# A change to a kernel

A Trainium2 kernel in Tile. Each change is traced through the code before it is run; then its result is given, and at the end why.

## The kernel

This version passes the check below.

~~~python
from contextlib import ExitStack
import concourse.bass as bass
import concourse.tile as tile
from concourse import mybir
from concourse._compat import with_exitstack
F32 = mybir.dt.float32
BF16 = mybir.dt.bfloat16
F32R = mybir.dt.float32r
U32 = mybir.dt.uint32
I32 = mybir.dt.int32
AF = mybir.ActivationFunctionType
ALU = mybir.AluOpType
P = 128
TB = 512
TOP_K = 2
SCALING = 2.0
PIECE = 2
DEPTH = 2
WARM = 30
AHEAD = 3
LOAD_AHEAD = 7
@with_exitstack
def moe_then_lora(ctx: ExitStack, tc: tile.TileContext, xT, cond, skill, shared, wbT, bias,
                  As, BsT, outT):
    nc = tc.nc
    C, NT = xT.shape
    B, E = cond.shape
    NC = C // P
    CW = 3 * C
    PW = PIECE * CW
    NPC = skill.shape[0] // (E * P)
    NI = NPC * PIECE
    R = P // E
    S = NT // B
    T = S // TB
    const = ctx.enter_context(tc.tile_pool(name="const", bufs=1))
    rawp = ctx.enter_context(tc.tile_pool(name="rawp", bufs=4))
    wp = ctx.enter_context(tc.tile_pool(name="wp", bufs=7))
    xs = ctx.enter_context(tc.tile_pool(name="xs", bufs=4))
    xr = ctx.enter_context(tc.tile_pool(name="xr", bufs=2))
    work = ctx.enter_context(tc.tile_pool(name="work", bufs=4))
    resp = ctx.enter_context(tc.tile_pool(name="resp", bufs=4))
    post = ctx.enter_context(tc.tile_pool(name="post", bufs=2))
    ps_gu = ctx.enter_context(tc.tile_pool(name="ps_gu", bufs=2, space=bass.MemoryType.PSUM))
    ps_y = ctx.enter_context(tc.tile_pool(name="ps_y", bufs=2, space=bass.MemoryType.PSUM))
    def xview(n0):
        return xT[:, n0:n0 + TB].rearrange("(c p) n -> p c n", p=P)
    logits = const.tile([P, B, E], F32, name="logits")
    nc.gpsimd.dma_start(out=logits, in_=bass.AP(cond.tensor, 0, [[0, P], [E, B], [1, E]]))
    row = const.tile([P, NPC], I32, name="row")
    nc.gpsimd.iota(row, pattern=[[1, NPC]], base=0, channel_multiplier=NPC)
    gate_w, at = [], []
    def router():
        for b in range(B):
            top = const.tile([P, 8], F32, name=f"top{b}")
            nc.vector.max(out=top, in_=logits[:, b, :])
            sel = const.tile([P, 8], U32, name=f"sel{b}")
            nc.vector.max_index(out=sel, in_max=top, in_values=logits[:, b, :])
            rows = []
            for k in range(TOP_K):
                a = const.tile([P, NPC], I32, name=f"at{b}{k}")
                nc.vector.scalar_tensor_tensor(
                    a, sel[:, k:k + 1].to_broadcast([P, NPC]), float(P * NPC), row, ALU.mult, ALU.add
                )
                rows.append(a)
            at.append(rows)
            gap = const.tile([P, 1], F32, name=f"gap{b}")
            nc.vector.tensor_tensor(gap, top[:, 1:2], top[:, 0:1], ALU.subtract)
            ex = const.tile([P, 1], F32, name=f"ex{b}")
            nc.scalar.activation(ex, gap, AF.Exp)
            den = const.tile([P, 1], F32, name=f"den{b}")
            nc.vector.tensor_scalar(den, ex, 1.0, None, ALU.add)
            gw = const.tile([P, TOP_K], F32, name=f"gw{b}")
            nc.vector.reciprocal(gw[:, 0:1], den)
            nc.vector.tensor_tensor(gw[:, 1:2], ex, gw[:, 0:1], ALU.mult)
            gate_w.append(gw)
    def split(pool, src, shape, name, **kw):
        hi = pool.tile(shape, F32R, name=f"{name}_hi", **kw)
        nc.vector.tensor_copy(hi, src)
        lo = pool.tile(shape, F32R, name=f"{name}_lo", **kw)
        nc.vector.tensor_tensor(lo, src, hi.bitcast(F32), ALU.subtract)
        return hi, lo
    raw_x, x_split = {}, {}
    def load_x(blk, cs=range(NC)):
        if blk not in raw_x:
            raw_x[blk] = xr.tile([P, NC, TB], F32, name="x_raw")
        for c in cs:
            nc.sync.dma_start(
                out=raw_x[blk][:, c, :], in_=xT[c * P:(c + 1) * P, blk * TB:(blk + 1) * TB]
            )
    def split_x(blk, cs=range(NC)):
        if blk not in x_split:
            x_split[blk] = tuple(xs.tile([P, NC, TB], F32R, name=n) for n in ("x_hi", "x_lo"))
        hi, lo = x_split[blk]
        for c in cs:
            nc.vector.tensor_copy(hi[:, c, :], raw_x[blk][:, c, :])
            nc.vector.tensor_tensor(
                lo[:, c, :], raw_x[blk][:, c, :], hi[:, c, :].bitcast(F32), ALU.subtract
            )
    chunks = [(b, s, ic) for b in range(B) for s in range(1 + TOP_K) for ic in range(NI)]
    raw_w, w_split = {}, {}
    def load_first(cols):
        if 0 not in raw_w:
            raw = rawp.tile([P, PIECE, CW], F32, name="w_raw")
            raw_w["first"] = raw.rearrange("p i w -> p (i w)")
            for i in range(PIECE):
                raw_w[i] = raw[:, i, :]
        nc.sync.dma_start(out=raw_w["first"][:, cols], in_=shared[0:P, cols])
    def split_first(cols, lo_eng):
        if 0 not in w_split:
            w_split[0] = tuple(wp.tile([P, CW], F32R, name=n) for n in ("w_hi", "w_lo"))
        hi, lo = w_split[0]
        nc.scalar.copy(hi[:, cols], raw_w[0][:, cols])
        lo_eng.tensor_tensor(lo[:, cols], raw_w[0][:, cols], hi[:, cols].bitcast(F32), ALU.subtract)
    def load_w(j):
        b, s, ic = chunks[j]
        q = ic // PIECE
        raw = rawp.tile([P, PIECE, CW], F32, name="w_raw")
        flat = raw.rearrange("p i w -> p (i w)")
        if s == 0:
            nc.sync.dma_start(out=flat, in_=shared[q * P:(q + 1) * P, :])
        else:
            nc.gpsimd.indirect_dma_start(
                out=flat, out_offset=None, in_=skill,
                in_offset=bass.IndirectOffsetOnAxis(ap=at[b][s - 1][:, q:q + 1], axis=0),
                bounds_check=E * P * NPC - 1,
            )
        for i in range(PIECE):
            raw_w[j + i] = raw[:, i, :]
    def split_w_hi(j):
        w_split[j] = tuple(wp.tile([P, CW], F32R, name=n) for n in ("w_hi", "w_lo"))
        nc.vector.tensor_copy(w_split[j][0], raw_w[j])
    def split_w_lo(j):
        hi, lo = w_split[j]
        nc.vector.tensor_tensor(lo, raw_w[j], hi.bitcast(F32), ALU.subtract)
    weff = []
    def load_lora():
        As_sb = const.tile([P, C], F32, name="As_sb")
        nc.sync.dma_start(out=As_sb, in_=As)
        BsT_sb = const.tile([P, C], F32, name="BsT_sb")
        nc.sync.dma_start(out=BsT_sb, in_=BsT)
        wbT_sb = const.tile([P, NC, C], F32, name="wbT_sb")
        nc.sync.dma_start(out=wbT_sb, in_=wbT.rearrange("(c p) o -> p c o", p=P))
        bias_sb = const.tile([P, NC], F32, name="bias_sb")
        nc.sync.dma_start(out=bias_sb, in_=bias.rearrange("(c p) -> p c", p=P))
        mix = const.tile([P, B], F32, name="mix")
        for e in range(E):
            nc.sync.dma_start(
                out=mix[e * R:(e + 1) * R, :], in_=bass.AP(cond.tensor, e, [[0, R], [E, B]])
            )
        return As_sb, BsT_sb, wbT_sb, bias_sb, mix
    def make_weff(As_sb, BsT_sb, wbT_sb, mix):
        As_split = split(const, As_sb, [P, C], "As")
        for b in range(B):
            sb = post.tile([P, C], F32, name="sb")
            nc.vector.tensor_scalar(sb, BsT_sb, mix[:, b:b + 1], SCALING, ALU.mult, ALU.mult)
            sb_split = split(post, sb, [P, C], "sb")
            wps = ps_gu.tile([P, NC, C], F32, name="wps", tag="g")
            for c in range(NC):
                product(wps[:, c, :], [
                    (cut(As_split, slice(None), slice(c * P, (c + 1) * P)), sb_split)
                ])
            we = post.tile([P, NC, C], F32, name="we")
            nc.vector.tensor_tensor(we, wps, wbT_sb, ALU.add)
            weff.append(split(const, we, [P, NC, C], f"we{b}"))
    def product(ps, terms):
        n = 0
        for (lh, ll), (rh, rl) in terms:
            for l, r in ((lh, rh), (lh, rl), (ll, rh)):
                nc.tensor.matmul(ps, lhsT=l, rhs=r, start=(n == 0), stop=(n == 3 * len(terms) - 1))
                n += 1
    def cut(pair, *idx):
        return tuple(t[idx] for t in pair)
    y_ps = {}
    def gate_up(j, blk, between):
        b, s, ic = chunks[j]
        out = []
        for h, tag in enumerate(("g", "u")):
            ps = ps_gu.tile([P, TB], F32, name=tag, tag=tag)
            product(ps, [
                (cut(w_split[j], slice(None), slice((h * NC + c) * P, (h * NC + c + 1) * P)),
                 cut(x_split[blk], slice(None), c, slice(None)))
                for c in range(NC)
            ])
            out.append(ps)
        g, u = out
        ge = work.tile([P, TB], F32, name="ge")
        nc.scalar.activation(ge, g, AF.Gelu_apprx_tanh)
        act = work.tile([P, TB], F32, name="act")
        if s == 0:
            nc.vector.tensor_tensor(act, ge, u, ALU.mult)
        else:
            nc.vector.scalar_tensor_tensor(act, ge, gate_w[b][:, s - 1:s], u, ALU.mult, ALU.mult)
        hi = work.tile([P, TB], F32R, name="act_hi")
        nc.scalar.copy(hi, act)
        between()
        lo = work.tile([P, TB], F32R, name="act_lo")
        nc.vector.tensor_tensor(lo, act, hi.bitcast(F32), ALU.subtract)
        return hi, lo
    xa_split = {}
    xa_full = {}
    def down(j, blk, act):
        b, s, ic = chunks[j]
        first, last = s == 0 and ic == 0, s == TOP_K and ic == NI - 1
        if first:
            y_ps[blk] = ps_y.tile([P, NC, TB], F32, name="y")
        y = y_ps[blk]
        (dh, dl), (ah, al) = w_split[j], act
        for n, (d, a) in enumerate(((dh, ah), (dl, ah), (dh, al))):
            for c in range(NC):
                o = 2 * C + c * P
                nc.tensor.matmul(
                    y[:, c, :], lhsT=d[:, o:o + P], rhs=a,
                    start=first and n == 0, stop=last and n == 2,
                )
        if last:
            xf = xr.tile([P, NC, TB], F32, name="x_res")
            nc.sync.dma_start(out=xf, in_=xview(blk * TB))
            xa = post.tile([P, NC, TB], F32, name="xa")
            hi = post.tile([P, NC, TB], F32R, name="xa_hi")
            lo = post.tile([P, NC, TB], F32R, name="xa_lo")
            for c in range(NC):
                nc.vector.tensor_tensor(xa[:, c, :], y[:, c, :], xf[:, c, :], ALU.add)
                nc.scalar.copy(hi[:, c, :], xa[:, c, :])
                nc.vector.tensor_tensor(lo[:, c, :], xa[:, c, :], hi[:, c, :].bitcast(F32), ALU.subtract)
            xa_full[blk], xa_split[blk] = xa, (hi, lo)
    def lora(blk, bias_sb, halves=1):
        b = blk // T
        for w in (bass.ts(i, TB // halves) for i in range(halves)):
            for oc in range(NC):
                o = ps_gu.tile([P, TB], F32, name="o", tag=("g", "u")[oc % 2])
                product(o[:, w], [
                    (cut(weff[b], slice(None), c, slice(oc * P, (oc + 1) * P)),
                     cut(xa_split[blk], slice(None), c, w))
                    for c in range(NC)
                ])
                res = resp.tile([P, TB], F32, name="res")
                nc.vector.scalar_tensor_tensor(
                    res[:, w], o[:, w], bias_sb[:, oc:oc + 1], xa_full[blk][:, oc, w], ALU.add, ALU.add
                )
                nc.sync.dma_start(
                    out=outT[oc * P:(oc + 1) * P, blk * TB:(blk + 1) * TB][:, w], in_=res[:, w]
                )
    cold = const.tile([P, P], BF16, name="cold")
    nc.vector.memset(cold, 0.0)
    warm = ps_gu.tile([P, P], F32, name="warm", tag="g")
    for _ in range(WARM):
        nc.tensor.matmul(warm, lhsT=cold, rhs=cold, start=True, stop=True)
    gate, up, dn = (slice(i * C, (i + 1) * C) for i in range(3))
    load_x(0, [0])
    load_first(gate)
    load_x(0, [1])
    load_first(up)
    load_x(1)
    load_first(dn)
    load_first(slice(CW, PW))
    for j in range(PIECE, 3 * PIECE, PIECE):
        load_w(j)
    loaded = 3 * PIECE
    split_x(0, [0])
    split_first(gate, nc.gpsimd)
    split_x(0, [1])
    split_first(up, nc.gpsimd)
    router()
    split_x(1)
    split_first(dn, nc.gpsimd)
    lora_in = load_lora()
    bias_sb = lora_in[3]
    steps = [(j, b, s, ic, t) for j, (b, s, ic) in enumerate(chunks) for t in range(T)]
    late, late_lora, todo = [], [], []
    split_w_hi(1)
    todo.append((split_w_lo, 1))
    done = 2
    for j, b, s, ic, t in steps:
        while done < len(chunks) and done <= j + AHEAD:
            todo += [(split_w_hi, done), (split_w_lo, done)]
            done += 1
        if loaded < len(chunks) and loaded <= j + LOAD_AHEAD:
            load_w(loaded)
            loaded += PIECE
        if s == TOP_K and b + 1 < B and t == 0 and ic < T:
            load_x((b + 1) * T + ic)
        if s == TOP_K and b + 1 < B and t == 0 and NC <= ic < NC + T:
            todo += [(split_x, (b + 1) * T + ic - NC)]
        def between():
            if todo:
                f, at = todo.pop(0)
                f(at)
        blk = b * T + t
        act = gate_up(j, blk, between)
        while len(todo) > 2:
            between()
        if len(late) == DEPTH:
            down(*late.pop(0))
        late.append((j, blk, act))
        if late_lora and ic * T + t >= DEPTH and s == 0:
            lora(late_lora.pop(0), bias_sb)
        if (b, s, ic, t) == (0, 0, 4, 0):
            make_weff(lora_in[0], lora_in[1], lora_in[2], lora_in[4])
        if s == TOP_K and ic == NI - 1:
            late_lora.append(blk)
    while late:
        down(*late.pop(0))
    while late_lora:
        lora(late_lora.pop(0), bias_sb, 1 if late_lora else 2)
    last = {}
    for ins in nc.cur_bb.bb.instructions:
        if ins.engine in last:
            tc.add_manual_dep(
                ins, last[ins.engine],
                mybir.DependencyInfo(mybir.DependencyClass.NoSync, mybir.DependencyReason.DATA),
                reason="order",
            )
        last[ins.engine] = ins.name
def kernel(x, cond_8, L0_cond_skill_gate, L0_cond_skill_up, L0_cond_skill_down,
           L0_cond_shared_gate, L0_cond_shared_up, L0_cond_shared_down,
           L1_cond_W_base, L1_cond_b_base, L1_cond_As, L1_cond_Bs):
    import numpy as np
    import concourse.bacc as bacc
    from concourse.bass_utils import run_bass_kernel_spmd
    B, S, C = x.shape
    E, _, I = L0_cond_skill_gate.shape
    NC, NI = C // P, I // P
    NPC = NI // PIECE
    def mlp(gate, up, down):
        a = np.stack([np.asarray(gate), np.asarray(up)], axis=1).reshape(-1, 2, NC, P, NI, P)
        a = a.transpose(0, 3, 4, 1, 2, 5).reshape(-1, P, NI, 2 * C)
        d = np.asarray(down).reshape(-1, NI, P, C).transpose(0, 2, 1, 3)
        return np.concatenate([a, d], axis=3).reshape(-1, P, NPC, PIECE * 3 * C)
    arrays = {
        "xT": np.ascontiguousarray(np.asarray(x).reshape(B * S, C).T),
        "cond": np.ascontiguousarray(cond_8),
        "skill": np.ascontiguousarray(
            mlp(L0_cond_skill_gate, L0_cond_skill_up, L0_cond_skill_down)
        ).reshape(E * P * NPC, -1),
        "shared": np.ascontiguousarray(
            mlp(np.asarray(L0_cond_shared_gate)[None], np.asarray(L0_cond_shared_up)[None],
                np.asarray(L0_cond_shared_down)[None])[0].transpose(1, 0, 2)
        ).reshape(NPC * P, -1),
        "wbT": np.ascontiguousarray(np.asarray(L1_cond_W_base).T),
        "bias": np.ascontiguousarray(L1_cond_b_base),
        "As": np.ascontiguousarray(L1_cond_As).reshape(-1, C),
        "BsT": np.ascontiguousarray(np.asarray(L1_cond_Bs).transpose(0, 2, 1)).reshape(-1, C),
    }
    nc = bacc.Bacc("TRN2", target_bir_lowering=False, num_devices=1)
    args = [
        nc.dram_tensor(f"in_{n}", a.shape, mybir.dt.from_np(a.dtype), kind="ExternalInput").ap()
        for n, a in arrays.items()
    ]
    args.append(nc.dram_tensor("outT", (C, B * S), F32, kind="ExternalOutput").ap())
    with tile.TileContext(nc) as tc:
        moe_then_lora(tc, *args)
    r = run_bass_kernel_spmd(nc, [{f"in_{n}": a for n, a in arrays.items()}], core_ids=[0])
    return np.ascontiguousarray(r.results[0]["outT"].T).reshape(B, S, C)
~~~

## The check

Each version is built for the chip and then run in the instruction-level simulator with its race detector on. The run must end, and the outputs must be finite and agree with the reference within bounds. A version can fail by a data race, a semaphore race, a deadlock, NaN or inf, wrong values, a read of memory that it has not written, or a refusal by the build. The simulator fills memory that was never written with NaN and refuses most reads of bytes that still belong to an earlier tile. Tile gives a tile its slot at its first write; tiles of one tag take their slots in the order in which the code first writes them, while other ready work may be reordered; a deadlock over slots is found when the kernel is built.

## Change 1, to the kernel above

~~~diff
--- before.py
+++ after.py
@@ -49,31 +49,31 @@
     nc.gpsimd.dma_start(out=logits, in_=bass.AP(cond.tensor, 0, [[0, P], [E, B], [1, E]]))
     row = const.tile([P, NPC], I32, name="row")
     nc.gpsimd.iota(row, pattern=[[1, NPC]], base=0, channel_multiplier=NPC)
-    gate_w, at = [], []
-    def router():
+    top = const.tile([P, B, 8], F32, name="top")
+    gap = const.tile([P, B], F32, name="gap")
+    ex = const.tile([P, B], F32, name="ex")
+    sel = const.tile([P, B, 8], U32, name="sel")
+    at = const.tile([P, B, TOP_K, NPC], I32, name="at")
+    den = const.tile([P, B], F32, name="den")
+    gate_w = const.tile([P, TOP_K, B], F32, name="gate_w")
+    def router_max():
         for b in range(B):
-            top = const.tile([P, 8], F32, name=f"top{b}")
-            nc.vector.max(out=top, in_=logits[:, b, :])
-            sel = const.tile([P, 8], U32, name=f"sel{b}")
-            nc.vector.max_index(out=sel, in_max=top, in_values=logits[:, b, :])
-            rows = []
-            for k in range(TOP_K):
-                a = const.tile([P, NPC], I32, name=f"at{b}{k}")
-                nc.vector.scalar_tensor_tensor(
-                    a, sel[:, k:k + 1].to_broadcast([P, NPC]), float(P * NPC), row, ALU.mult, ALU.add
-                )
-                rows.append(a)
-            at.append(rows)
-            gap = const.tile([P, 1], F32, name=f"gap{b}")
-            nc.vector.tensor_tensor(gap, top[:, 1:2], top[:, 0:1], ALU.subtract)
-            ex = const.tile([P, 1], F32, name=f"ex{b}")
-            nc.scalar.activation(ex, gap, AF.Exp)
-            den = const.tile([P, 1], F32, name=f"den{b}")
-            nc.vector.tensor_scalar(den, ex, 1.0, None, ALU.add)
-            gw = const.tile([P, TOP_K], F32, name=f"gw{b}")
-            nc.vector.reciprocal(gw[:, 0:1], den)
-            nc.vector.tensor_tensor(gw[:, 1:2], ex, gw[:, 0:1], ALU.mult)
-            gate_w.append(gw)
+            nc.vector.max(out=top[:, b, :], in_=logits[:, b, :])
+    def router_exp():
+        nc.vector.tensor_tensor(gap, top[:, :, 1], top[:, :, 0], ALU.subtract)
+        nc.scalar.activation(ex, gap, AF.Exp)
+    def router_index():
+        for b in range(B):
+            nc.vector.max_index(out=sel[:, b, :], in_max=top[:, b, :], in_values=logits[:, b, :])
+        for b in range(B):
+            nc.vector.scalar_tensor_tensor(
+                at[:, b], sel[:, b, 0:TOP_K].unsqueeze(2).to_broadcast([P, TOP_K, NPC]), float(P * NPC),
+                row.unsqueeze(1).to_broadcast([P, TOP_K, NPC]), ALU.mult, ALU.add,
+            )
+    def router_weights():
+        nc.vector.tensor_scalar(den, ex, 1.0, None, ALU.add)
+        nc.vector.reciprocal(gate_w[:, 0, :], den)
+        nc.vector.tensor_tensor(gate_w[:, 1, :], ex, gate_w[:, 0, :], ALU.mult)
     def split(pool, src, shape, name, **kw):
         hi = pool.tile(shape, F32R, name=f"{name}_hi", **kw)
         nc.vector.tensor_copy(hi, src)
@@ -122,7 +122,7 @@
         else:
             nc.gpsimd.indirect_dma_start(
                 out=flat, out_offset=None, in_=skill,
-                in_offset=bass.IndirectOffsetOnAxis(ap=at[b][s - 1][:, q:q + 1], axis=0),
+                in_offset=bass.IndirectOffsetOnAxis(ap=at[:, b, s - 1, q:q + 1], axis=0),
                 bounds_check=E * P * NPC - 1,
             )
         for i in range(PIECE):
@@ -149,20 +149,23 @@
                 out=mix[e * R:(e + 1) * R, :], in_=bass.AP(cond.tensor, e, [[0, R], [E, B]])
             )
         return As_sb, BsT_sb, wbT_sb, bias_sb, mix
-    def make_weff(As_sb, BsT_sb, wbT_sb, mix):
-        As_split = split(const, As_sb, [P, C], "As")
-        for b in range(B):
-            sb = post.tile([P, C], F32, name="sb")
-            nc.vector.tensor_scalar(sb, BsT_sb, mix[:, b:b + 1], SCALING, ALU.mult, ALU.mult)
-            sb_split = split(post, sb, [P, C], "sb")
-            wps = ps_gu.tile([P, NC, C], F32, name="wps", tag="g")
-            for c in range(NC):
-                product(wps[:, c, :], [
-                    (cut(As_split, slice(None), slice(c * P, (c + 1) * P)), sb_split)
-                ])
-            we = post.tile([P, NC, C], F32, name="we")
-            nc.vector.tensor_tensor(we, wps, wbT_sb, ALU.add)
-            weff.append(split(const, we, [P, NC, C], f"we{b}"))
+    lora_w = {}
+    def weff_split(b):
+        if b == 0:
+            lora_w["As"] = split(const, As_sb, [P, C], "As")
+        sb = post.tile([P, C], F32, name="sb")
+        nc.vector.tensor_scalar(sb, BsT_sb, mix[:, b:b + 1], SCALING, ALU.mult, ALU.mult)
+        lora_w["sb", b] = split(const, sb, [P, C], f"sb{b}")
+    def weff_mix(b):
+        lora_w["ps", b] = wps = ps_gu.tile([P, NC, C], F32, name="wps", tag="g")
+        for c in range(NC):
+            product(wps[:, c, :], [
+                (cut(lora_w["As"], slice(None), slice(c * P, (c + 1) * P)), lora_w["sb", b])
+            ])
+    def weff_add(b):
+        we = post.tile([P, NC, C], F32, name="we")
+        nc.vector.tensor_tensor(we, lora_w["ps", b], wbT_sb, ALU.add)
+        weff.append(split(const, we, [P, NC, C], f"we{b}"))
     def product(ps, terms):
         n = 0
         for (lh, ll), (rh, rl) in terms:
@@ -190,7 +193,7 @@
         if s == 0:
             nc.vector.tensor_tensor(act, ge, u, ALU.mult)
         else:
-            nc.vector.scalar_tensor_tensor(act, ge, gate_w[b][:, s - 1:s], u, ALU.mult, ALU.mult)
+            nc.vector.scalar_tensor_tensor(act, ge, gate_w[:, s - 1, b:b + 1], u, ALU.mult, ALU.mult)
         hi = work.tile([P, TB], F32R, name="act_hi")
         nc.scalar.copy(hi, act)
         between()
@@ -222,6 +225,7 @@
             for c in range(NC):
                 nc.vector.tensor_tensor(xa[:, c, :], y[:, c, :], xf[:, c, :], ALU.add)
                 nc.scalar.copy(hi[:, c, :], xa[:, c, :])
+            for c in range(NC):
                 nc.vector.tensor_tensor(lo[:, c, :], xa[:, c, :], hi[:, c, :].bitcast(F32), ALU.subtract)
             xa_full[blk], xa_split[blk] = xa, (hi, lo)
     def lora(blk, bias_sb, halves=1):
@@ -258,15 +262,16 @@
         load_w(j)
     loaded = 3 * PIECE
     split_x(0, [0])
+    router_max()
     split_first(gate, nc.gpsimd)
     split_x(0, [1])
     split_first(up, nc.gpsimd)
-    router()
+    router_exp()
     split_x(1)
     split_first(dn, nc.gpsimd)
-    lora_in = load_lora()
-    bias_sb = lora_in[3]
-    steps = [(j, b, s, ic, t) for j, (b, s, ic) in enumerate(chunks) for t in range(T)]
+    As_sb, BsT_sb, wbT_sb, bias_sb, mix = load_lora()
+    steps = [(j, *chunks[j], t) for j in range(len(chunks)) for t in range(T)]
+    steps[-2 * T:] = sorted(steps[-2 * T:], key=lambda step: step[-1])
     late, late_lora, todo = [], [], []
     split_w_hi(1)
     todo.append((split_w_lo, 1))
@@ -295,8 +300,16 @@
         late.append((j, blk, act))
         if late_lora and ic * T + t >= DEPTH and s == 0:
             lora(late_lora.pop(0), bias_sb)
-        if (b, s, ic, t) == (0, 0, 4, 0):
-            make_weff(lora_in[0], lora_in[1], lora_in[2], lora_in[4])
+        if (b, s, t) == (0, 0, 0):
+            if ic == 0:
+                router_index()
+            if ic == 1:
+                router_weights()
+            if 3 <= ic < 3 + B:
+                todo.append((weff_split, ic - 3))
+            if 4 <= ic < 4 + B:
+                weff_mix(ic - 4)
+                todo.append((weff_add, ic - 4))
         if s == TOP_K and ic == NI - 1:
             late_lora.append(blk)
     while late:
~~~

### Trace

1. The hunks in order.
- Router: the per-`b` tiles become batched `const` tiles `top [P,B,8]`, `gap`, `ex`, `den [P,B]`, `sel [P,B,8]`, `at [P,B,2,NPC]`, `gate_w [P,2,B]`, in four functions.
- `load_w`: the gather index is now `at[:, b, s - 1, q:q + 1]`.
- `make_weff` becomes `weff_split`, `weff_mix`, `weff_add`; the `sb` split moves to `const`; `wps` keeps PSUM tag "g".
- `gate_up`: the scalar is `gate_w[:, s - 1, b:b + 1]`.
- `down`: the `lo` writes move to a second loop.
- Driver: router calls are spread out, the last `2 * T` steps are sorted by `t`, and the weff pieces are placed at `ic` 3 and up, partly through `todo`.

2. Sizes. The shapes are not printed. `load_x(0, [0])`, `load_x(0, [1])` suggest NC = 2, C = 256; `load_x(1)` suggests T = 2; the name's "r4" does not fit R = P // E = 16 for E = 8, so padding or another meaning is unseen. The passing code needs `ic == 4`, and NI = NPC * 2 is even, so NI >= 6. B is not printed. With NC = 2, `y` takes 2 banks × 2 bufs and "g", "u" take 2 + 2 banks, 8 in all, unchanged by the diff.

3. Router values. `top` is written by `router_max()` after the `logits` DMA and read in `router_exp()`. `gap = top[:, :, 1] - top[:, :, 0]` per `b`, fp32 with step 8, both inputs starting at partition 0. `gate_w[:, 0, :] = 1/(1 + ex)` and `gate_w[:, 1, :] = ex * gate_w[:, 0, :]`, so `gate_w[:, s - 1, b:b + 1]` is a [P, 1] fp32 operand holding the old `gw[:, s - 1:s]`. `at[:, b, k, q] = sel[b, k] * P * NPC + row[q]`, small integers, exact in fp32. Its operands have two free dims with a zero step each, and all partitions come from dim 0. Whether the builder takes `unsqueeze` and a two-free-dim `scalar_tensor_tensor` the Trainium skill does not say; this stays an open risk.

4. Is `at` read before `router_index()` writes it? The write is traced at the end of step (j = 0, t = 0). Before the loop, `load_w(2)` and `load_w(4)` have `s == 0` for NI >= 6. In step (0, 0), `loaded = 6 <= 0 + 7`, so `load_w(6)` is traced before `router_index()`. With NI >= 8, chunk 6 has `s == 0` and reads `shared`. With NI = 6, chunk 6 is `s == 1` and would read unwritten `at`. The next load, `load_w(8)`, needs `8 <= j + 7`, so j = 1, after the write. The place closes for NI >= 8, and only the unprinted value 6 would open it. The local `f, at = todo.pop(0)` is bound inside `between` and leaves the tile name alone. `gate_w` is written at `ic == 1` and first read at `s == 1`, j = NI.

5. The `todo` queue around the weff pieces, T = 2. At j = 0, t = 0 the queue holds lo1, hi2, lo2, hi3, lo3; `between` pops one and the `while len(todo) > 2` pops two, leaving [hi3, lo3]. At t = 1 one pops: [lo3]. At j = 1: [lo3, hi4, lo4] → [hi4, lo4] → [lo4]. The same repeats at j = 2, leaving [lo5].
- j = 3, t = 0: [hi6, lo6], then ws0 is appended. t = 1: `between` pops hi6, leaving [lo6, ws0].
- j = 4, t = 0: [lo6, ws0, hi7, lo7]; `between` pops lo6, the `while` pops ws0, leaving [hi7, lo7]. Then ws1 is appended (B >= 2), `weff_mix(0)` runs, wa0 is appended.
So `lora_w["As"]` and `lora_w["sb", 0]` exist and are written before `weff_mix(0)` reads them.
- j = 4, t = 1: [hi7, lo7, ws1, wa0]; `between` pops hi7, the `while` pops lo7, leaving [ws1, wa0].
- j = 5, t = 0: [ws1, wa0, hi8, lo8]; `between` pops ws1, the `while` pops wa0. Then `weff_mix(1)` finds its key.

6. The "g" slots. `weff_add(0)`, the only reader of `wps`, is now two steps after `weff_mix(0)`. Tag "g" has `bufs=2`. Tiles in write order: g(4,0), wps0, g(4,1), g(5,0). g(4,0) is released after its Gelu. wps0 holds one slot until `nc.vector.tensor_tensor(we, lora_w["ps", b], wbT_sb, ALU.add)`. g(4,1) takes the slot of g(4,0). Does g(5,0) wait for wps0? wa0 is traced after `act(5,0)` on VectorE, the closing loop fixes the order per engine, and `act(5,0)` needs the Gelu of g(5,0). If g(5,0) could only take the slot of wps0, that would be a cycle. Slots come from a free pool at first write, and g(4,1) is released by its Gelu on ScalarE, which depends only on its matmuls and earlier work. g(5,0) takes that slot, "g" runs single-buffered while wps0 holds the other slot, and no cycle forms.

7. The second batch. After j = 5, t = 0 the queue is [hi8, lo8, wa1] for B = 2; t = 1 pops hi8; j = 6, t = 0 pops lo8 and then wa1. wps1 is written after wa0 is traced and lives across g(5,1) and g(6,0), the same pattern. For larger B each wa(b) is popped by the `while` just before `weff_mix(b + 1)`, so in traced order at most one `wps` is live. `weff` is appended in `b` order, well before the first `lora` at b = 1. `wps` is 2 × 256 × 4 = 2048 bytes, one bank; the c = 1 group starts after the c = 0 group ends, and the Trainium skill's page "PSUM — Partial Sum Buffer" states that `first_mm` clears bits and not data, so the c = 0 result stays readable.

8. Do the extra queue items delay a weight split past its use? Chunk j + 3 is queued at step j, and the queue is cut to two entries each step, so both halves pop within two steps of being among the last two. hi7 and lo7 pop at (4, 1), needed at j = 7. Before the sorted tail the tag "w_hi" holds chunks j - 1 to j + 3 at most, 5 of 7 slots.

9. The sorted tail. With J the last chunk, the stable sort gives (J-1,0), (J,0), (J-1,1), (J,1). Both splits are done by then. Per block, `down` still sees J-1 before J, so `last` with `stop` and the read of `y` come after every accumulation. At (J,0) the popped `down` is (J-2,1), at (J-1,1) it is (J-1,0), at (J,1) it is (J,0); the final `while late` does (J-1,1), (J,1). `late_lora` receives the blocks in order, and both `lora` calls follow their `down`. Live `act_hi` tiles stay at 3 of 4.

10. The second loop in `down` reads `hi[:, c, :]`, written by `nc.scalar.copy` in the first loop for every c, and Tile tracks that dependency. Space: `post` loses two tags of 2 × 1 KiB and `const` gains 2 KiB per batch, a net of zero for B = 2. `As_sb`, `mix` and the rest are bound by `load_lora()` before any weff call.

11. No fault is certain. The riskiest new access is `wps` held in tag "g" across two gate tiles; it is closed by `nc.scalar.activation(ge, g, AF.Gelu_apprx_tanh)`, which frees the other slot without needing `weff_add`. Behind it stand the batched index instruction at the build and the case NI = 6. The forecast is a pass.

Verdict before the run: it passes the check (chance of passing: 77 in 100).

### Result

The version passed the check.

## Why change 1 passed

A near version read memory that it had not written:

~~~text
RuntimeError: Attempt to read data for sbuf tensor at_93 (id: 12) accessed memory that's uninitialized
~~~

From that version to this one:

~~~diff
--- before.py
+++ after.py
@@ -302,6 +302,8 @@
             lora(late_lora.pop(0), bias_sb)
         if (b, s, t) == (0, 0, 0):
+            if ic == 0:
+                router_index()
             if ic == 1:
-                todo += [(lambda _: router_index(), 0), (lambda _: router_weights(), 0)]
+                router_weights()
             if 3 <= ic < 3 + B:
                 todo.append((weff_split, ic - 3))
~~~

The tightest place is the trace order of `at`. Its only writer is `router_index()`, and its reader is the gather in `load_w`, `ap=at[:, b, s - 1, q:q + 1]`, which runs ahead under `loaded <= j + LOAD_AHEAD`. The rule comes from the code and the message: a read traced before its writer has no write to wait for and meets unwritten bytes. In the earlier kernel `router()` ran before the loop.

Here `if ic == 0: router_index()` traces the write at the end of step j = 0, t = 0. `load_w(6)` comes before it and `load_w(8)` after it, at the top of j = 1, since 8 <= 1 + 7.

The near version queued `router_index` at the end of the `ic == 1` step, after `load_w(8)`; with T = 2 it pops at j = 2, before `load_w(10)` at j = 3. The message names `at_93` as uninitialized but not the reader. The reader is `load_w(8)` by elimination: `load_w(2)`, `load_w(4)` and `load_w(6)` are traced before the write in both versions and this one passed, and `load_w(10)` comes after it in both. So NI is 8: chunk 6 still reads `shared` and chunk 8 is the first gather.

The `wps` tile held in tag "g" raised no deadlock at the build. Behaviour on the chip: not run.

The trace in hindsight. Step 4 decided it: it placed `router_index()` after `load_w(6)` and before `load_w(8)`, and named NI = 6 as the case that would break. Step 11 ranked `wps` as the riskiest access, while the near version's fault lies in the order of `at`; step 4 did not note that chunk 8 is the first gather. Step 2 guessed NC, C and T and left B and NI open; the counts in steps 4 to 10 rest on those unprinted shapes. The result settles that NI is not 6, that the build accepts the batched `scalar_tensor_tensor` of step 3, and that the "g" slots of step 6 form no cycle.

To carry over. When setup work is moved into a loop or a deferred queue, find the step at which its write is traced and compare it with the first reader, including prefetches such as a gather issued several chunks ahead. Run the look-ahead condition with numbers up to the first chunk that uses the moved tile.
